# A change to a kernel

A Trainium2 kernel in raw Bass. Each change is traced through the code before it is run; then its result is given, and at the end why.

## The inputs

From the reference program:

~~~python
kernel_name = 'mk_flamingo_gated_d1_seqx_r4_0a0707'
~~~

The reference program's inputs, by name, type and shape:

~~~text
x: float32 [4, 1024, 256]
ctx_768: float32 [4, 154, 192]
mask_BxS2_bk0: bool [4, 154]
g_xattn: float32 [1]
g_ffn: float32 [1]
L0_xattn_W_q: float32 [256, 512]
L0_xattn_W_k: float32 [192, 512]
L0_xattn_W_v: float32 [192, 512]
L0_xattn_W_o: float32 [512, 256]
L0_xattn_b_o: float32 [256]
L0_ffn_gate_w: float32 [32, 256]
L0_ffn_e_bias: float32 [32]
L0_ffn_up_w: float32 [32, 128, 256]
L0_ffn_down_w: float32 [32, 256, 128]
L0_ffn_shared_up_w: float32 [512, 256]
L0_ffn_shared_down_w: float32 [256, 512]
~~~

## The kernel

This version passes the check below. Parts that the changes do not touch are left out, as marked.

~~~python
from contextlib import ExitStack
import concourse.bass as bass
from concourse import mybir
F32 = mybir.dt.float32
BF16 = mybir.dt.bfloat16
I32 = mybir.dt.int32
U32 = mybir.dt.uint32
U8 = mybir.dt.uint8
ALU = mybir.AluOpType
ACT = mybir.ActivationFunctionType
AX_X = mybir.AxisListType.X
P = 128
# ... lines 13 to 17 left out
N_TOK, D = 4096, 256
NB, J = 4, 154
NH, DH, INNER = 8, 64, 512
KC, MC = D // P, INNER // P
NE, NG, GE, TOPG, TOPK = 32, 8, 4, 4, 6
NT = N_TOK // P
TB = 4
# ... lines 25 to 31 stand in the diff
REGION = N_TOK + P
# ... lines 33 to 40 stand in the diff
Q_AT = PROB_AT + NCH * P
ATT_AT = Q_AT + MC * P
# ... lines 43 to 50 stand in the diff
AHEAD, STORE_LAG = 8, 15
R_ID, R_W, R_TO, R_BASE, ROW = D, D + TOPK, D + 2 * TOPK, D + 3 * TOPK, D + 3 * TOPK + 2
GAP, FULL = 5, 3
DVE_NORM = tuple(t for t in range(10, NT) if t % 4 in (2, 3))
ACT_NORM = tuple(t for t in range(10, NT) if t % 4 in (0, 1))
ROW_0 = DUMMY - TOPK * N_TOK
EARLY, EARLY_PAIRS, XT_EARLY = 10, 14, 16
SEG_END = (EARLY, EARLY, 12, 16, 20, 24, 28, 30, 31, NT)
NSEG = len(SEG_END)
NTAB = -(-NSEG // 4)
# ... lines 61 to 69 left out
LATE = [(i, s) for i in range(FULL, NBLK) for s in range(8) if i >= GAP or s >= 4][:-2 * TB]
SHARED_STEP = {10 + 11 * k // 3: task for k, task in enumerate(LATE)}
LAST = NBLK - 1
def flamingo_block(nc, x, x_t, ctx_t, mask, g_xattn, g_ffn, w_q, w_k, w_v, w_o, b_o, gate_t, e_bias,
# ... lines 74 to 76 left out
    rows = nc.dram_tensor("routed_rows", [DUMMY + NE * P + P, ROW], F32, kind="Internal").ap()
    parts = nc.dram_tensor("token_parts", [TOPK * N_TOK + N_TILES * P, D], F32, kind="Internal").ap()
    part_tiles = parts[0:TOPK * N_TOK, :].rearrange("(t p k) d -> t p (k d)", p=P, k=TOPK)
    with ExitStack() as ctx:
        def sb(name, shape, dt):
            return ctx.enter_context(nc.sbuf_tensor(name, shape, dt))
        def sem(name):
            return ctx.enter_context(nc.semaphore(name))
        ps = ctx.enter_context(nc.psum_tensor("ps", [P, 8, 512], F32))
        x_all = sb("x_all", [P, NT, D], F32)
        big = sb("big", [P, TAIL + 4 * TB * P + TB * ROW + 432], F32)
        xt_in = big[:, 0:V_AT].rearrange("p (t c n) -> p t c n", t=NT, c=KC)
        v_all = [big[:, V_AT + b * V_SIZE:V_AT + (b + 1) * V_SIZE] for b in range(NB)]
        k_all = big[:, K_AT:PROB_AT].rearrange("p (m n) -> p m n", m=MC)
        att_t = big[:, ATT_AT:ATT_AT + INNER]
        w_exp = big[:, 0:TAIL].rearrange("p (e n) -> p e n", e=NE)
        w_shared = sb("w_shared", [P, 2048], F32)
        up_sh = w_shared[:, 0:1024].rearrange("p (c s n) -> p c s n", c=KC, s=4)
        down_sh = w_shared[:, 1024:2048].rearrange("p (s n) -> p s n", s=4)
        gate_w = sb("gate_w", [P, KC, NE], F32)
# ... lines 97 to 102 left out
        bias_o = sb("bias_o", [P, D], F32)
# ... lines 104 to 106 left out
        ones_bf = sb("ones_bf", [P, P], BF16)
# ... lines 108 to 113 left out
        mask_bf = sb("mask_bf", [P, NB, J], BF16)
        mv2 = sb("mv2", [P, 2 * TB, 2], F32)
        rstd2 = sb("rstd2", [P, TB], F32)
        x_n1 = sb("x_n1", [P, 2, D], F32)
        x1t = sb("x1t", [P, KC, P], F32)
        mean_w = x1t[:, 1, :]
        q_t = [big[:, Q_AT:ATT_AT].rearrange("p (m n) -> p m n", m=MC),
               x_n1[:, :, :].rearrange("p a d -> p (a d)").rearrange("p (m n) -> p m n", m=MC)]
# ... lines 122 to 132 left out
        att = sb("att", [P, 3 * NCH * P], F32)
        prob = [att[:, 0:NCH * P], att[:, NCH * P:2 * NCH * P], big[:, PROB_AT:Q_AT]]
        x_n2c = att[:, 0:TB * ROW].rearrange("p (t d) -> p t d", t=TB)
        prob_t = att[:, 2 * NCH * P:3 * NCH * P]
# ... lines 137 to 139 left out
        x2t = [a.rearrange("p (c n) -> p c n", c=KC) for a in (
            hid_0[:, 0:1024], hid_0[:, 1024:2048], mid[:, 0:1024], mid[:, 1024:2048], mid[:, 2048:3072],
            mid[:, 12 * ROW:12 * ROW + 1024], mid[:, 12 * ROW + 1024:12 * ROW + 2048], att[:, 2816:3840])]
        sums = big[:, 0:N_LAST * TOPK * D].rearrange("p (r k d) -> p r k d", r=N_LAST, k=TOPK)
        parts_sb = [a.rearrange("p (k d) -> p k d", k=TOPK) for a in (
            big[:, TAIL:TAIL + TOPK * D], big[:, TAIL + TOPK * D:TAIL + 2 * TOPK * D],
            x_n2[:, :, :].rearrange("p t d -> p (t d)")[:, 0:TOPK * D])]
# ... lines 147 to 150 left out
        score, biased, key = [routing[:, i * P:(i + 1) * P].rearrange("p (t e) -> p t e", t=TB) for i in (1, 2, 3)]
# ... lines 152 to 162 left out
        y_sb = [hid_0[:, i * 512:(i + 1) * 512] for i in range(4)] + [
            hot[:, :, :, :].rearrange("p t k e -> p (t k e)")[:, 256:768],
            picked[:, :, :, :].rearrange("p t k e -> p (t k e)")[:, 0:512],
            x_n2[:, :, :].rearrange("p t d -> p (t d)")[:, TOPK * D:TOPK * D + 512],
            big[:, TAIL + 2 * TOPK * D:TAIL + 2 * TOPK * D + 512]]
        mask_u8 = picked[:, :, :, :].rearrange("p t k e -> p (t k e)")[:, 0:NB * J // 4].bitcast(U8)
# ... lines 169 to 196 left out
        wk, wv, wq, wo = [flat[:, i * 1024:(i + 1) * 1024].rearrange("p (c n) -> p c n", c=n)
                          for i, n in enumerate((2, 2, KC, MC))]
        ctx_w = mid[:, 0:2 * NB * WIN].rearrange("p (c b w) -> p c b w", c=2, b=NB)
# ... lines 200 to 214 left out
        s_ready = sem("constants_ready")
        s_tanh = sem("tanh_ready")
        s_mask = sem("mask_row_ready")
        s_wos = sem("output_weights_scaled")
        s_xb = sem("output_bias_added")
        s_mp = sem("map_psum")
        s_ma = sem("map_saved_by_act")
        s_mv = sem("map_saved_by_dve")
        s_var = sem("variance_taken")
        s_hq = sem("queries_and_heads_out_psum")
        s_q = sem("queries")
        s_sc = sem("scores_psum")
        s_half = sem("bank_1_writes_of_upper_rows")
        s_max = sem("max_ready")
        s_exp = sem("exp_ready")
        s_rs = sem("sum_inverted")
        s_pn = sem("prob_ready")
        s_pnv = sem("prob_ready_by_dve")
        s_pna = sem("prob_ready_by_act")
        s_ptp = sem("prob_t_first_and_rest_psum")
        s_pt = sem("prob_t")
        s_at = sem("heads_out_t")
        s_av = sem("attn_out_psum")
        s_x1 = sem("residual_ready")
# ... lines 239 to 276 left out
        s_pp = sem("parts_psum")
        s_fin = sem("tile_finished")
        s_st = sem("output_stored")
        norm_sets = [x_n2[:, 0:TB, :], x_n2[:, TB:2 * TB, :], x_n2b, x_n2c]
        def normed_blk(b):
            return norm_sets[b % 3 if b < NBLK - 1 else 3]
        def normed(t):
            return normed_blk(t // TB)[:, t % TB, :]
        def x2t_bank(b, j):
            return 5 if j == 0 else 6 if b < NBLK - 1 else 4
        def down_bank(t):
            return 4 if t >= NT - TB and t % 2 else 5
        def up_bank(i, s):
            return 4 if i < LAST else s
        def ring_row(p):
            return ring[:, p % AHEAD, :, :] if p % AHEAD < 6 else ring_end[:, p % AHEAD - 6, :, :]
        def xt(p):
            return xt_early[p % 2] if p < XT_EARLY else xt_late[:, p % 2, :]
        block = ctx.enter_context(nc.Block())
        def map_groups():
            for b in range(0, NB, 2):
                for m in range(MC):
# ... lines 299 to 304 left out
            return (g + 2) // 2 if eng == 0 else (g + 1) // 2
        @block.sync
        def _(sp):
            def load_x(i):
                sp.dma_start(x_all[:, 8 * i:8 * i + 8, :], x_tiles[:, 8 * i:8 * i + 8, :]).then_inc(s_x[i], 16)
            def load_x_t(i):
# ... lines 311 to 317 stand in the diff
            sp.dma_start(wv, w_v).then_inc(s_wv, 16)
            load_ctx(2)
            sp.dma_start(wq, w_q).then_inc(s_wq, 16)
            load_x(0)
            load_x_t(0)
            sp.dma_start(wo, w_o).then_inc(s_wo, 16)
# ... lines 324 to 326 left out
            sp.wait_ge(s_ready, 1)
            sp.dma_start(rows[DUMMY:DUMMY + NE * P, :].rearrange("(t p) d -> p t d", p=P),
                         pad_row[:].unsqueeze(1).broadcast_to([P, NE, ROW])).then_inc(s_zf, 16)
            sp.dma_start(w_shared[:], w_sh).then_inc(s_sh, 16)
            for i in range(2):
                sp.wait_ge(s_hq, NT // 2 * (i + 1))
                sp.dma_start(w_exp[:, 8 * i:8 * i + 8, :], w_moe[:, 8 * i:8 * i + 8, :]).then_inc(s_we[i], 16)
            sp.wait_ge(s_av, NT)
            sp.dma_start(w_exp[:, 16:NE, :], w_moe[:, 16:NE, :]).then_inc(s_we[2], 16)
            sp.wait_ge(s_end, 1)
            regs = [[sp.alloc_register(f"sp_row_{i}_{j}") for j in range(4)] for i in range(4)]
            def pad_ends(q):
                sp.load(regs[q % 4], end_i[0:1, 4 * q:4 * q + 4])
                for j in range(4):
                    at = sp.snap(regs[q % 4][j], min_val=0, max_val=DUMMY)
                    sp.dma_start(rows[bass.ds(at, P), :], pad_row[:]).then_inc(s_zf, 16)
            for q in range(5):
                pad_ends(q)
            for i in range(3):
                sp.wait_ge(s_sca[i], 16 * 24)
            sp.wait_ge(s_row, 1)
            sp.wait_ge(s_up, 4 * 4)
            def load_rows(p):
                if p % 2 == 0:
                    sp.load(regs[p // 2 % 4], row_i[0:1, 2 * p:2 * p + 4])
                if p >= AHEAD:
                    sp.wait_ge(s_rt, p - AHEAD + 1)
                    sp.wait_ge(s_pick, (p - AHEAD) // 2 + 1)
                for j in range(2):
                    at = sp.snap(regs[p // 2 % 4][p % 2 * 2 + j], min_val=0, max_val=DUMMY + NE * P)
                    sp.dma_start(ring_row(p)[:, j, :], rows[bass.ds(at, P), :]).then_inc(s_ld[p % AHEAD], 16)
            def store(t):
                sp.wait_ge(s_fin, t + 1)
                sp.dma_start(out_tiles[t], x_all[:, t, :]).then_inc(s_st, 16)
            for p in range(N_PAIRS):
                if p == 2048 // (2 * ROW):
                    pad_ends(6)
                    sp.wait_ge(s_up, 4 * 5)
# ... lines 365 to 368 left out
                if p == EARLY_PAIRS:
                    for i in range(3):
                        sp.wait_ge(s_sca[i], 16 * 24 * len(range(i, NBLK, 3)))
                    sp.wait_ge(s_zf, 16 * (NE + 1))
# ... lines 373 to 375 left out
            sp.wait_ge(s_ed, N_PAIRS)
            for i in range(N_LAST):
# ... lines 378 to 381 left out
                if t in SEG_END:
                    done = DONE[SEG_END.index(t) + 1] if t < SEG_END[-2] else N_PAIRS
                    for j in range(8):
                        sp.wait_ge(s_ys[j], 32 * -(-(done - j) // 8))
                sp.dma_start(sums[:, i, :, :].rearrange("p k d -> p (k d)"), part_tiles[NT - N_LAST + i]).then_inc(s_pl2[i], 16)
            sp.wait_ge(s_st, 16 * NT)
        @block.gpsimd
# ... lines 389 to 396 stand in the diff
            for r in range(3):
                nc.gpsimd.memset(norm_sets[r][:, :, R_BASE:ROW], 0.0)
            nc.gpsimd.memset(run[:], 0.0)
            nc.gpsimd.memset(group_2[:, :, NG:12], -BIG)
            nc.gpsimd.memset(masked[:, :, NE:NE + 2], -BIG)
            nc.gpsimd.memset(mean_w, 1.0 / D).then_inc(s_clr, 1)
# ... lines 403 to 408 left out
            def normalise(T):
                pool.wait_ge(s_rs, T + 1)
                p3 = prob[T % 3].rearrange("p (h j) -> p h j", h=NH)[:, :, 0:J]
                nc.gpsimd.tensor_tensor(p3, p3, rsum[:, T % 2, :].unsqueeze(2).broadcast_to([P, NH, J]),
                                        ALU.mult).then_inc(s_pn, 1)
            def scatter(i):
# ... lines 415 to 417 left out
                nc.gpsimd.indirect_dma_start(
                    rows, bass.IndirectOffsetOnAxis(ap=slots[:, t, k:k + 1], axis=0), normed(t), None
                ).then_inc(s_sca[t // TB % 3], 16)
            def slot_step(T, k):
                if k == 0:
                    pool.wait_ge(s_hq, T + 2)
                elif k == 1 and T < NT:
                    pool.wait_ge(s_sc, T + 1)
                elif k == 2:
                    pool.wait_ge(s_ptp, 2 * T - 3)
                elif k == 3:
                    pool.wait_ge(s_av, T - 2)
                elif k == 4:
                    pool.wait_ge(s_ptp, 2 * T - 2)
                elif k == 5:
                    pool.wait_ge(s_pt, 3 * T - 3)
# ... lines 434 to 448 left out
            pool.wait_ge(s_rk, NBLK - 1)
# ... lines 450 to 463 left out
            pool.wait_ge(s_x2p, NBLK)
            two_rows(first + 18)
            pool.wait_ge(s_lg, NBLK)
            two_rows(first + 20)
            pool.wait_ge(s_lt, NBLK)
# ... lines 469 to 475 left out
            pool.wait_ge(s_rk, NBLK)
# ... lines 477 to 500 left out
            for p in range(N_PAIRS):
# ... lines 502 to 505 left out
                for j in range(2):
                    nc.gpsimd.indirect_dma_start(
                        parts, bass.IndirectOffsetOnAxis(ap=place[:, p // 2 % 8, p % 2 * 2 + j:p % 2 * 2 + j + 1], axis=0),
                        y_sb[p % 8][:, j * D:(j + 1) * D], None,
                        bounds_check=bound, oob_is_err=False).then_inc(s_ys[p % 8], 16)
        @block.scalar
        def _(act):
            A = nc.scalar
            act.dma_start(gates[:, 0:1], g_xattn.partition_broadcast(P)).then_inc(s_const, 16)
            act.dma_start(gates[:, 1:2], g_ffn.partition_broadcast(P)).then_inc(s_const, 16)
            act.dma_start(cst[:], consts).then_inc(s_const, 16)
            act.dma_start(bias_o[:], b_o.partition_broadcast(P)).then_inc(s_const, 16)
            act.dma_start(bias_e[:], e_bias.partition_broadcast(P)).then_inc(s_const, 16)
            act.dma_start(gate_w[:], gate_t).then_inc(s_const, 16)
            act.dma_start(mask_u8, mask.rearrange("b j -> (b j)").partition_broadcast(P)).then_inc(s_mrow, 16)
            def save_q(T):
                act.wait_ge(s_hq, T + 1)
                A.activation(q_t[T % 2].rearrange("p m n -> p (m n)"), ps[:, 6, :], ACT.Copy).then_inc(s_q, 1)
            for g, (kind, b, n) in enumerate(groups):
                if g % 2:
                    continue
                bank = RING_BANKS[g % 7]
                act.wait_ge(s_mp, g + 1)
                if g == FIRST_Q + 3:
                    save_q(0)
                if g == 6:
                    act.wait_ge(s_const, 16 * 6)
                    A.activation(tanh_g[:], gates[:], ACT.Tanh).then_inc(s_tanh, 1)
                    act.drain()
                if g == 12:
                    act.wait_ge(s_wo, 16)
                    A.activation(wo, wo, ACT.Copy, scale=tanh_g[:, 0:1]).then_inc(s_wos, 1)
                if kind == "k":
# ... lines 539 to 545 stand in the diff
                if q == 0 and T >= 3:
                    act.wait_ge(s_ptp, 2 * T - 4)
                for i in range(BANK_H[q]):
                    h = BANK_0[q] + i
                    ins = A.activation(prob[T % 3][:, h * JP:h * JP + J], ps[:, q, i * J:(i + 1) * J], ACT.Exp,
                                       bias=nmax[:, T % 2, h:h + 1], scale=rstd1[:, T:T + 1], accum_out=esum[:, T % 2, h:h + 1])
                ins.then_inc(s_exp, 1)
            def normalise(T):
                act.wait_ge(s_rs, T + 1)
                for h in range(NH):
                    p1 = prob[T % 3][:, h * JP:h * JP + J]
                    ins = A.activation(p1, p1, ACT.Copy, scale=rsum[:, T % 2, h:h + 1])
                ins.then_inc(s_pna, 1)
            def save_prob_t(T, g):
                if g <= 1:
                    act.wait_ge(s_ptp, 2 * T + g + 1)
                if g == 0 and T >= 1:
                    act.wait_ge(s_hq, T + 4)
                n = 256 if g == 2 else 512
# ... lines 565 to 571 stand in the diff
                    act.wait_ge(s_dn, 2 * (i - 1))
                h = h_shared[i][:, s, :]
                A.activation(h, ps[:, s, :], ACT.Relu).then_inc(s_relu, 1)
                act.drain()
                A.activation(h, h, ACT.Square).then_inc(s_h, 1)
            def hidden_late(i, s):
                act.wait_ge(s_up, 4 * i + s + 1)
# ... lines 579 to 581 left out
                A.activation(h, ps[:, up_bank(i, s), :], ACT.Relu).then_inc(s_relu, 1)
                act.drain()
                A.activation(h, h, ACT.Square).then_inc(s_h, 1)
            def save_x2t(b, j):
                act.wait_ge(s_x2p, b + 1)
                if b == NBLK - 1:
                    act.wait_ge(s_av, NT)
                A.activation(x2t[b][:, :, 256 * j:256 * j + 256].rearrange("p c (t n) -> p c t n", t=2),
                             ps[:, x2t_bank(b, j), :].rearrange("p (t c n) -> p c t n", t=2, c=KC), ACT.Copy).then_inc(s_x2t, 1)
            def logits_exp(b):
# ... lines 592 to 594 left out
                A.activation(exp_t[:], ps[:, 5, 0:P], ACT.Exp, scale=-1.0).then_inc(s_le, 1)
            for T in range(NT + 3):
# ... lines 597 to 602 left out
                if T % 4 == 3 and T >= 7:
                    save_x2t((T - 7) // 4, 0)
                    save_x2t((T - 7) // 4, 1)
                    exps(T, 0)
                    save_prob_t(T - 2, 1)
                    save_prob_t(T - 2, 2)
                    exps(T, 1)
                    exps(T, 2)
# ... lines 611 to 621 stand in the diff
                    logits_exp((T - 7) // 4)
            act.wait_ge(s_av, NT)
            for i in range(2):
                for s in range(4):
                    hidden(i, s)
            save_x2t(7, 0)
            save_x2t(7, 1)
# ... lines 629 to 632 left out
            def save_rows_t(p):
# ... lines 634 to 638 left out
                A.activation(xt(p), ps[:, p % 2, :], ACT.Copy).then_inc(s_xts, 1)
            regs = [[act.alloc_register(f"act_exp_{i}_{j}") for j in range(4)] for i in range(2)]
            def copy_up(p):
# ... lines 642 to 647 left out
                for j in range(2):
                    e = act.snap(regs[p // 2 % 2][p % 2 * 2 + j], min_val=0, max_val=NE - 1)
                    ins = A.activation(w_up[p % 2][:, j, :], w_exp[:, bass.ds(e, 1), 0:256].rearrange("p a n -> p (a n)"), ACT.Copy)
                ins.then_inc(s_ewu, 1)
            def save_out(p):
# ... lines 653 to 658 left out
                for j in range(2):
                    ins = A.activation(y_sb[p % 8][:, j * D:(j + 1) * D], ps[:, 6, j * D:(j + 1) * D], ACT.Copy,
                                       scale=pair_w[:, p // 2 % 8, j, 0:1])
                ins.then_inc(s_ey[0], 1)
            def load_parts(t):
# ... lines 664 to 670 left out
                for k in range(0, TOPK, 2):
                    act.dma_start(parts_sb[t % 3][:, k:k + 2, :].rearrange("p k d -> p (k d)"),
                                  part_tiles[t][:, k * D:(k + 2) * D]).then_inc(s_pl[t % 3], 16)
# ... lines 674 to 692 left out
        def _(dve):
            V = nc.vector
            def newton(var, y, a, half, tmp):
                V.tensor_scalar(a, var, EPS, None, ALU.add)
                V.tensor_scalar(half, var, EPS, -0.5, ALU.add, ALU.mult)
# ... lines 698 to 702 left out
                for _ in range(3):
                    V.tensor_tensor(a, y, y, ALU.mult)
                    dve.drain()
                    V.tensor_tensor(a, a, half, ALU.mult)
# ... lines 707 to 709 left out
            def constants():
# ... lines 711 to 713 left out
                V.tensor_scalar(mask_bf[:].rearrange("p b j -> p (b j)"), mask_u8, -1.0, MASKED / DH, ALU.add, ALU.mult).then_inc(s_mask, 1)
# ... lines 715 to 726 left out
            def norm_in_scale(a, b):
                dve.drain()
                n = slice(a, b)
                newton(mv1[:, n, 1], rstd1[:, n], nwt[:, 0, n], nwt[:, 1, n], nwt[:, 2, n])
            for g, (kind, b, n) in enumerate(groups):
                if g % 2 == 0:
                    continue
                bank = RING_BANKS[g % 7]
                dve.wait_ge(s_mp, g + 1)
                if kind == "k":
# ... lines 737 to 743 stand in the diff
                    norm_in_scale(0, 4)
                if g == 7:
                    constants()
                if g == 11:
                    dve.wait_ge(s_wm, 1)
                    for c in range(KC):
                        ins = V.tensor_tensor(wq[:, c, :], wq[:, c, :], ps[:, 6, :], ALU.subtract)
                    ins.then_inc(s_wc, 1)
                    stats(4)
                    stats(6)
                    norm_in_scale(4, 8)
            def maxima(T, q):
                if q == 0:
                    dve.wait_ge(s_sc, T + 1)
                h, n = BANK_0[q], BANK_H[q]
                V.tensor_reduce(nmax[:, T % 2, h:h + n], ps[:, q, 0:n * J].rearrange("p (a j) -> p a j", a=n),
# ... lines 760 to 766 left out
            def normalise(T):
                p3 = prob[T % 3].rearrange("p (h j) -> p h j", h=NH)[:, :, 0:J]
                V.tensor_tensor(p3, p3, rsum[:, T % 2, :].unsqueeze(2).broadcast_to([P, NH, J]), ALU.mult).then_inc(s_pnv, 1)
            def residual_add(T):
                dve.wait_ge(s_av, T + 1)
                dve.wait_ge(s_xb, T + 1)
                V.tensor_tensor(x_all[:, T, :], ps[:, 7, 0:D], x_all[:, T, :], ALU.add).then_inc(s_x1, 1)
# ... lines 774 to 778 left out
            def norm_out(b):
                mv, y = mv2[:, b % 2 * TB:(b % 2 + 1) * TB, :], rstd2[:]
                a, half, tmp = [nwt[:, i, 0:TB] for i in range(3)]
# ... lines 782 to 784 left out
                V.tensor_scalar(half, mv[:, :, 1], EPS, -0.5, ALU.add, ALU.mult)
# ... lines 786 to 802 left out
                V.tensor_tensor(a, a, half, ALU.mult)
# ... lines 804 to 811 left out
                for _ in range(2):
                    V.tensor_tensor(a, y, y, ALU.mult)
                    dve.drain()
                    V.tensor_tensor(a, a, half, ALU.mult)
# ... lines 816 to 818 left out
                if 3 <= b < NBLK - 1:
                    dve.wait_ge(s_x2p, b - 2)
                    dve.wait_ge(s_sca[b % 3], 16 * 24 * (b // 3))
                for i in range(TB):
                    T = TB * b + i
                    V.tensor_scalar(normed(T)[:, 0:D], x_all[:, T, :], mv[:, i, 0:1], rstd2[:, i:i + 1],
                                    ALU.subtract, ALU.mult).then_inc(s_xn2, 1)
# ... lines 826 to 829 left out
            def add_late(t):
                dve.wait_ge(s_dn2, t - TB * FULL + 1)
                V.scalar_tensor_tensor(x_all[:, t, :], ps[:, down_bank(t), t % 2 * D:(t % 2 + 1) * D], tanh_g[:, 1:2], x_all[:, t, :],
                                       ALU.mult, ALU.add).then_inc(s_acc2, 1)
            first, other, low, chosen = [grp[:, i, :, :] for i in range(4)]
# ... lines 835 to 841 left out
            def router_groups():
# ... lines 843 to 848 left out
                V.tensor_tensor(low, mn[:, :, 0:16:2], mn[:, :, 1:16:2], ALU.max)
                dve.drain()
                V.tensor_tensor(other, other, low, ALU.max)
# ... lines 852 to 880 left out
            def router_slots(b):
                dve.wait_ge(s_rk, b + 1)
                V.tensor_tensor(key[:], ps[:, 5, 0:P].rearrange("p (t e) -> p t e", t=TB),
# ... lines 884 to 888 left out
                V.tensor_tensor(key[:], key[:], sel[:], ALU.mult)
                V.tensor_tensor(live, live, run_d[:], ALU.add)
                dve.drain()
                for i in range(TB):
                    V.max(best[:, i, :], key[:, i, :])
# ... lines 894 to 896 left out
                if TB * b + 3 in SEG_END:
                    seg = SEG_END.index(TB * b + 3) + 1
                    V.tensor_tensor(run[:, seg * NE:(seg + 1) * NE], live, sel[:, 3, :], ALU.subtract)
                if TB * b + 2 in SEG_END:
                    seg = SEG_END.index(TB * b + 2) + 1
                    V.tensor_tensor(run[:, seg * NE:(seg + 1) * NE], live, run_h[:], ALU.subtract)
                    if TB * b + 2 == EARLY:
                        V.tensor_tensor(run[:, (seg + 1) * NE:(seg + 2) * NE], live, run_h[:], ALU.subtract)
                if TB * (b + 1) in SEG_END[:-1]:
                    seg = SEG_END.index(TB * (b + 1)) + 1
                    V.tensor_copy(run[:, seg * NE:(seg + 1) * NE], live)
                V.tensor_tensor(hot[:], key[:].unsqueeze(2).broadcast_to([P, TB, TOPK, NE]),
# ... lines 909 to 982 left out
            V.tensor_tensor(tiles_bf[:], tiles_c[:, 0, :, :], tiles_c[:, 1, :, :], ALU.subtract)
            V.tensor_tensor(tiles_f, tiles_c[:, 0, :, :], tiles_c[:, 1, :, :], ALU.subtract).then_inc(s_til, 1)
# ... lines 985 to 990 left out
            V.tensor_tensor(excl[:], cum[:], tiles_f[:, :, 0], ALU.subtract)
            V.tensor_tensor(skip[:], tiles_c[:, 0, :, 0], cum[:], ALU.subtract)
            dve.drain()
            for a, (_, n) in enumerate(TABLES):
# ... lines 995 to 998 left out
            for a, (_, n) in enumerate(TABLES):
# ... lines 1000 to 1008 left out
            def pick_rows(q):
# ... lines 1010 to 1013 left out
                at = 2 * q % AHEAD
                r = (ring[:, at:at + 2, :, :] if at < 6 else ring_end).rearrange("p a j d -> p (a j) d")
# ... lines 1016 to 1031 left out
            def save_out(p):
# ... lines 1033 to 1038 left out
                V.tensor_tensor(y_sb[p % 8].rearrange("p (j d) -> p j d", j=2),
                                ps[:, 7, :].rearrange("p (j d) -> p j d", j=2),
                                w.unsqueeze(2).broadcast_to([P, 2, D]), ALU.mult).then_inc(s_ey[1], 1)
            def add_parts(t, step):
# ... lines 1043 to 1046 left out
                elif step == 1:
# ... lines 1048 to 1085 left out
            for i in range(2, N_LAST):
# ... lines 1087 to 1090 left out
                dve.drain()
                V.tensor_tensor(x_all[:, t, :], x_all[:, t, :], g[:, 0, :], ALU.add)
                dve.drain()
                dve.wait_ge(s_pp, i - 1)
                V.tensor_tensor(x_all[:, t, :], ps[:, t % 4, 0:D], x_all[:, t, :], ALU.add).then_inc(s_fin, 1)
        @block.tensor
        def _(pe):
            M = nc.tensor.matmul
            pe.wait_ge(s_ones, 1)
            for i in range(WARM):
                M(ps[:, 6, 0:P], ones_bf[:], ones_bf[:], start=True, stop=True)
            pe.wait_ge(s_clr, 1)
            pe.wait_ge(s_wk, 16)
            def queries(T):
                if T % 8 == 0:
                    pe.wait_ge(s_xt[T // 8], 16)
                if T >= 1:
                    pe.wait_ge(s_q, T)
                if T >= 9 and T % TB == 1:
                    pe.wait_ge(s_x2t, 2 * ((T - 9) // TB) + 2)
                for m in range(MC):
                    for c in range(KC):
# ... lines 1113 to 1118 stand in the diff
                    pe.wait_ge((s_ma, s_mv)[(g - 7) % 2], saved((g - 7) % 2, g - 7))
                if kind == "k":
# ... lines 1121 to 1138 stand in the diff
                    for c in range(KC):
                        ins = M(ps[:, 6, :], mean_w, wq[:, c, :], start=c == 0, stop=c == KC - 1)
                    ins.then_inc(s_wm, 1)
                if g == FIRST_Q + 2:
                    pe.wait_ge(s_wc, 1)
                    queries(0).then_inc(s_hq, 1)
            queries(1).then_inc(s_hq, 1)
            pe.wait_ge(s_ma, saved(0, len(groups) - 1))
            pe.wait_ge(s_mv, saved(1, len(groups) - 1))
            pe.wait_ge(s_mask, 1)
            def bank_free(T, q):
                if T >= 1:
                    pe.wait_ge(s_exp, 3 * T - 2 + q)
            def mask_row(b, q):
                r = slice(0, DH) if q == 0 else slice(DH, 2 * DH)
                return M(ps[:, q, 0:BANK_H[q] * J].rearrange("p (h j) -> p h j", j=J), ones_bf[r, :],
                         mask_bf[r, b:b + 1, :].broadcast_to([DH, BANK_H[q], J]), start=True, stop=False,
                         skip_group_check=True)
            def head(T, m, half):
                b = T // (NT // NB)
                h = HALVES[m][half]
                q = 0 if h < BANK_0[1] else 1 if h < BANK_0[2] else 2
                r = slice(half * DH, (half + 1) * DH)
                at = (h - BANK_0[q]) * J
                return M(ps[:, q, at:at + J], q_t[T % 2][r, m, :], k_all[r, m, b * J:(b + 1) * J], start=False, stop=True,
                         skip_group_check=True)
            def scores(T):
                b = T // (NT // NB)
                pe.wait_ge(s_q, T + 1)
# ... lines 1168 to 1180 left out
            def probs_t(T, g):
                if g == 0:
                    if T in DVE_NORM:
                        pe.wait_ge(s_pnv, DVE_NORM.index(T) + 1)
                    elif T in ACT_NORM:
                        pe.wait_ge(s_pna, ACT_NORM.index(T) + 1)
                    else:
                        pe.wait_ge(s_pn, T + 1)
                    if T >= 1:
# ... lines 1190 to 1222 stand in the diff
                    pe.wait_ge(s_pt, 3 * NT)
                elif b >= 1:
                    pe.wait_ge(s_rkr, b)
                for i in range(2):
                    T = TB * b + 2 * j + i
                    for c in range(KC):
                        ins = nc.tensor.transpose(ps[:, x2t_bank(b, j), i * 256 + c * P:i * 256 + (c + 1) * P],
                                                  normed(T)[:, c * P:(c + 1) * P], ident)
                if j == 1:
                    ins.then_inc(s_x2p, 1)
            def logits(b):
                pe.wait_ge(s_x2t, 2 * b + 2)
                for c in range(KC):
                    for i in range(TB):
                        ins = M(ps[i * NE:(i + 1) * NE, 5, 0:P], gate_w[:, c, :], x2t[b][:, c, i * P:(i + 1) * P],
                                start=c == 0, stop=c == KC - 1, skip_group_check=True)
# ... lines 1239 to 1242 left out
            def ranks(b):
# ... lines 1244 to 1247 left out
                M(o, tri_bf[:], sel[:], start=True, stop=False, skip_group_check=True)
                M(o, ones_bf[:], live.unsqueeze(1).broadcast_to([P, TB, NE]), start=False, stop=False, skip_group_check=True)
                for i in range(TB - 1):
                    ins = M(o[:, i + 1:TB, :], ones_bf[:], sel[:, i:i + 1, :].broadcast_to([P, TB - 1 - i, NE]),
                            start=False, stop=i == TB - 2, skip_group_check=True)
                ins.then_inc(s_rk, 1)
            def up(i, s):
# ... lines 1255 to 1257 left out
                if i == 0 and s == 3:
                    pe.wait_ge(s_pt, 3 * NT)
                if s == 0:
                    pe.wait_ge(s_x2t, 2 * i + 2)
                if i >= 1:
                    pe.wait_ge(s_relu, 4 * i + s - 3)
                for c in range(KC):
                    ins = M(ps[:, s, :], up_sh[:, c, s, :], x2t[i][:, c, :], start=c == 0, stop=c == KC - 1)
                ins.then_inc(s_up, 1)
            def down(i, h):
                if h == 0:
                    pe.wait_ge(s_h, 4 * i + 4)
                if i == 0:
                    pe.wait_ge((s_q, s_x1)[h], NT)
                else:
                    pe.wait_ge(s_acc, 2 * i - 1 + h)
                for t in (2 * h, 2 * h + 1):
                    for s in range(4):
                        ins = M(ps[:, 6 + h, t % 2 * D:(t % 2 + 1) * D], h_shared[i][:, s, t * P:(t + 1) * P], down_sh[:, s, :],
                                start=s == 0, stop=s == 3, skip_group_check=True)
                ins.then_inc(s_dn, 1)
            def up_late(i, s):
                if s == 0:
# ... lines 1281 to 1283 left out
                for c in range(KC):
                    ins = M(ps[:, up_bank(i, s), :], up_sh[:, c, s, :], x2t[i][:, c, :], start=c == 0, stop=c == KC - 1)
                ins.then_inc(s_up, 1)
            def down_late(t):
# ... lines 1288 to 1291 left out
                elif t > TB * FULL:
                    pe.wait_ge(s_acc2, t - TB * FULL)
                h = h_odd if t // TB == FULL else h_late
                for s in range(4):
                    ins = M(ps[:, down_bank(t), t % 2 * D:(t % 2 + 1) * D], h[:, s, t % TB * P:(t % TB + 1) * P], down_sh[:, s, :],
                            start=s == 0, stop=s == 3, skip_group_check=True)
                ins.then_inc(s_dn2, 1)
            for T in range(NT + 3):
                if T < NT:
                    scores(T)
                elif T == NT + 1:
                    for s in range(3):
                        up(0, s)
                elif T == NT + 2:
# ... lines 1306 to 1344 left out
            pe.wait_ge(s_slot, NBLK)
            for a, (s, n) in enumerate(TABLES):
                for i in range(2):
                    at = 2 * (i * NTAB + a)
                    M(ps[0:n, 4, at:at + 2], run[:, (s + 1 - i) * NE:(s + 1 - i) * NE + n], ones_bf[:, 0:2], start=True, stop=True,
                      skip_group_check=True)
            M(ps[:, 4, 32:32 + NE], ones_bf[:], live, start=True, stop=True, skip_group_check=True).then_inc(s_cnt, 1)
            down(2, 1)
            pe.wait_ge(s_til, 1)
            for a, (_, n) in enumerate(TABLES):
                at = 64 + 2 * a
                for i in range(a):
                    M(ps[0:n, 4, at:at + 2], ones_bf[:, 0:n], tiles_bf[:, i, :], start=i == 0, stop=False, skip_group_check=True)
                ins = M(ps[0:n, 4, at:at + 2], cst[0:n, C_CUM:C_CUM + n], tiles_f[0:n, a, :], start=a == 0, stop=True,
                        skip_group_check=True)
# ... lines 1360 to 1362 left out
            for a, (_, n) in enumerate(TABLES):
                pe.wait_ge(s_pst, a + 1)
                M(ps[:, 5, 0:N_TILES], skip_m[0:n, a * P:(a + 1) * P], inside[0:n, a, 0:N_TILES], start=a == 0,
                  stop=a == NTAB - 1, skip_group_check=True)
            for a, (_, n) in enumerate(TABLES):
                ins = M(ps[0:2, 5, 256:256 + N_TILES], cst[0:n, C_EXP:C_EXP + 2], inside[0:n, a, 0:N_TILES], start=a == 0,
                        stop=a == NTAB - 1, skip_group_check=True)
# ... lines 1370 to 1378 left out
            def rows_t(p):
# ... lines 1380 to 1382 left out
                for j in range(2):
                    for c in range(KC):
# ... lines 1385 to 1389 left out
            def expert_up(p):
# ... lines 1391 to 1394 left out
                for j in range(2):
                    for c in range(KC):
                        ins = M(ps[:, 2 + p % 2, j * P:(j + 1) * P], w_up[p % 2][:, j, c * P:(c + 1) * P],
                                xt(p)[:, j * 256 + c * P:j * 256 + (c + 1) * P],
                                start=c == 0, stop=c == KC - 1, skip_group_check=True)
                return ins
            def expert_down(p):
# ... lines 1402 to 1408 left out
                for j in range(2):
                    e = expert(p, j)
                    ins = M(ps[:, 6 + p % 2, j * D:(j + 1) * D], h_t[p % 3][:, j * P:(j + 1) * P],
                            w_exp[:, bass.ds(e, 1), 256:512].rearrange("p a n -> p (a n)"),
                            start=True, stop=True, skip_group_check=True)
# ... lines 1414 to 1435 left out
            for t in range(2, N_LAST):
                pe.wait_ge(s_pl2[t], 16)
                for k in range(2, TOPK):
                    ins = M(ps[:, t, 0:D], ident, sums[:, t, k, :], start=k == 2, stop=k == TOPK - 1)
# ... lines 1440 to 1442 left out
def kernel(x, ctx_768, mask_BxS2_bk0, g_xattn, g_ffn, L0_xattn_W_q, L0_xattn_W_k, L0_xattn_W_v, L0_xattn_W_o,
# ... lines 1444 to 1456 left out
    def by_halves(a):
        a = np.asarray(a, f32)
        return a.reshape(a.shape[0], NH, DH)[:, [h for pair in HALVES for h in pair], :].reshape(a.shape[0], -1)
    up, down = np.asarray(L0_ffn_up_w), np.asarray(L0_ffn_down_w)
    ups = up.transpose(2, 0, 1).reshape(KC, P, NE, P).transpose(1, 2, 0, 3).reshape(P, NE, 2 * P)
    downs = down.transpose(2, 0, 1)
    sup = np.asarray(L0_ffn_shared_up_w).reshape(4, P, KC, P).transpose(3, 2, 0, 1).reshape(P, -1)
    sdn = np.asarray(L0_ffn_shared_down_w).reshape(D, 4, P).transpose(2, 1, 0).reshape(P, -1)
# ... lines 1465 to 1478 left out
    arrays = {
        "x": x.reshape(-1, D),
        "x_t": x.reshape(NT, P, KC, P).transpose(3, 0, 2, 1),
        "ctx_t": by_rows(np.asarray(ctx_768).transpose(2, 0, 1).reshape(-1, NB * J), 2),
        "mask": np.asarray(mask_BxS2_bk0),
        "g_xattn": np.asarray(g_xattn), "g_ffn": np.asarray(g_ffn),
        "w_q": by_rows(by_halves(L0_xattn_W_q), KC), "w_k": by_rows(by_halves(L0_xattn_W_k), 2),
        "w_v": by_rows(L0_xattn_W_v, 2), "w_o": by_rows(L0_xattn_W_o, MC),
        "b_o": np.asarray(L0_xattn_b_o), "gate_t": by_rows(np.asarray(L0_ffn_gate_w).T, KC),
# ... lines 1488 to 1502 left out
~~~

## The check

Each version is built for the chip and then run in the instruction-level simulator with its race detector on. The run must end, and the outputs must be finite and agree with the reference within bounds. A version can fail by a data race, a semaphore race, a deadlock, NaN or inf, wrong values, a read of memory that it has not written, or a refusal by the build. The simulator fills memory that was never written with NaN and refuses most reads of bytes that still belong to an earlier tile. The race detector takes semaphore waits and drains, with what follows from them, as order. Queue order serves between TensorE's matmuls and transposes, except in the row-tile case below; on another engine it does not order a compute instruction's write after an earlier compute instruction's read, whatever the distance. It also counts as data races, when nothing orders them, two engines on one PSUM bank and 32-partition quadrant, reads included; two matmuls from different row tiles of one tiling mode into one bank and quadrant; and two Pool instructions in which different Q7 cores both read or both write the same 16 partitions, the cores being counted from each operand's start partition. A wait on an engine's compute instruction covers its earlier compute instructions. Most reads of SBUF or PSUM bytes last written under another tensor's name are refused, padding included.

## Change 1, to the kernel above

~~~diff
--- before.py
+++ after.py
@@ -25,7 +25,6 @@
 NBLK = NT // TB
 JP = 160
 NCH = NH * JP // P
-N_WIN = 8
 BANK_H = (3, 2, 3)
 BANK_0 = (0, 3, 5)
 HALVES = ((0, 4), (1, 5), (2, 6), (3, 7))
@@ -33,8 +32,8 @@
 N_TILES = 224
 N_PAIRS = N_TILES // 2
 DUMMY = NE * REGION
-WIN = P + J + P
-V_SIZE = N_WIN * P
+KEY_0, V_SIZE = 32, INNER + 2 * P
+WIN = KEY_0 + P + DH
 V_AT = NT * D
 K_AT = V_AT + NB * V_SIZE
 PROB_AT = K_AT + MC * NB * J
@@ -43,8 +42,11 @@
 TAIL = NE * 512
 RING_BANKS = (0, 1, 2, 3, 4, 5, 7)
 FIRST_Q = 11
-HEAD_ORDER = ((0, 0), (1, 1), (0, 1), (1, 2), (2, 2), (3, 3), (2, 3), (3, 4), (4, 5), (5, 6), (4, 6), (5, 7), (6, 7),
-              (7, 8), (6, 8), (7, 9))
+HEADS_BANK = (5, 7)
+CHUNKS = (1, 2, 3, 6, 7, 8, 0, 4, 5, 9)
+FULL_KEYS = ((0, 0, 0), (3, 4, P))
+LOWER_KEYS = ((0, 1, INNER), (1, 1, INNER + P), (2, 3, 2 * P), (1, 2, 3 * P))
+UPPER_KEYS = ((2, 2, 2 * P), (1, 1, 3 * P), (2, 3, INNER), (3, 3, INNER + P))
 C_EYE, C_IOTA, C_BASE, C_TRI, C_CUM, C_TILE, C_EXP, C_SEG, C_PAD, C_DST = 0, 128, 160, 192, 320, 448, 672, 673, 674, 675
 C_UP = C_DST + TB * TOPK
 WARM = 56
@@ -311,7 +313,7 @@
                 sp.dma_start(xt_in[:, 8 * i:8 * i + 8, :, :], x_t[:, 8 * i:8 * i + 8, :, :]).then_inc(s_xt[i], 16)
             def load_ctx(b):
                 for c in range(2):
-                    sp.dma_start(ctx_w[:, c, b:b + 2, P:P + J],
+                    sp.dma_start(ctx_w[:, c, b:b + 2, KEY_0:KEY_0 + J],
                                  ctx_t[:, c, b * J:(b + 2) * J].rearrange("p (b j) -> p b j", b=2)).then_inc(s_ctx[b // 2], 16)
             load_ctx(0)
             sp.dma_start(wk, w_k).then_inc(s_wk, 16)
@@ -389,8 +391,8 @@
         def _(pool):
             nc.gpsimd.memset(ones_bf[:], 1.0).then_inc(s_ones, 1)
             for c in range(2):
-                nc.gpsimd.memset(ctx_w[:, c, :, 0:P], 0.0)
-                nc.gpsimd.memset(ctx_w[:, c, :, P + J:WIN], 0.0)
+                nc.gpsimd.memset(ctx_w[:, c, :, 0:KEY_0], 0.0)
+                nc.gpsimd.memset(ctx_w[:, c, :, KEY_0 + J:WIN], 0.0)
             for r in range(3):
                 nc.gpsimd.memset(prob[r].rearrange("p (h j) -> p h j", h=NH)[:, :, J:JP], 0.0)
             nc.gpsimd.memset(pad_row[:], 0.0)
@@ -539,7 +541,8 @@
                     A.activation(k_all[:, n, 2 * b * J:2 * (b + 1) * J], ps[:, bank, 0:2 * J], ACT.Copy,
                                  scale=DH ** -0.5).then_inc(s_ma, 1)
                 else:
-                    A.activation(v_all[b][:, 512 * n:512 * n + 512], ps[:, bank, :], ACT.Copy).then_inc(s_ma, 1)
+                    w = 2 * P if n else INNER
+                    A.activation(v_all[b][:, INNER * n:INNER * n + w], ps[:, bank, 0:w], ACT.Copy).then_inc(s_ma, 1)
             def exps(T, q):
                 if q < 2:
                     act.wait_ge(s_max, 2 * T + q + 1)
@@ -565,7 +568,8 @@
                 A.activation(prob_t[:, 512 * g:512 * g + n], ps[:, 3 + g % 2, 0:n], ACT.Copy).then_inc(s_pt, 1)
             def save_heads(T):
                 act.wait_ge(s_hq, T + 5)
-                A.activation(att_t, ps[:, 7, :], ACT.Copy).then_inc(s_at, 1)
+                A.activation(att_t.rearrange("p (a n) -> p a n", a=2), ps[:, HEADS_BANK[0]:HEADS_BANK[1] + 1:2, D:2 * D],
+                             ACT.Copy).then_inc(s_at, 1)
             def hidden(i, s):
                 act.wait_ge(s_up, 4 * i + s + 1)
                 if s == 0 and i >= 2:
@@ -611,11 +615,15 @@
                 else:
                     if T < NT:
                         exps(T, 0)
-                        exps(T, 1)
-                        exps(T, 2)
+                        if T % 4 != 1:
+                            exps(T, 1)
                     if 2 <= T < NT + 2:
                         save_prob_t(T - 2, 1)
                         save_prob_t(T - 2, 2)
+                    if T < NT:
+                        if T % 4 == 1:
+                            exps(T, 1)
+                        exps(T, 2)
                 if T - 1 in ACT_NORM:
                     normalise(T - 1)
                 if T % 4 == 3 and T >= 7:
@@ -737,7 +745,8 @@
                     V.tensor_scalar(k_all[:, n, 2 * b * J:2 * (b + 1) * J], ps[:, bank, 0:2 * J], DH ** -0.5, None,
                                     ALU.mult).then_inc(s_mv, 1)
                 else:
-                    V.tensor_copy(v_all[b][:, 512 * n:512 * n + 512], ps[:, bank, :]).then_inc(s_mv, 1)
+                    w = 2 * P if n else INNER
+                    V.tensor_copy(v_all[b][:, INNER * n:INNER * n + w], ps[:, bank, 0:w]).then_inc(s_mv, 1)
                 if g == 5:
                     stats(0)
                     stats(2)
@@ -1113,6 +1122,27 @@
                         ins = M(ps[:, 6, m * P:(m + 1) * P], wq[:, c, m * P:(m + 1) * P], xt_in[:, T, c, :],
                                 start=c == 0, stop=c == KC - 1, skip_group_check=True)
                 return ins
+            def two_heads(h, c):
+                return wv[:, c, :].rearrange("p (g n) -> p g n", g=2)[:, :, h * DH:(h + 1) * DH]
+            def map_half(b, bank, half, h, key, at, c):
+                return M(ps[half * DH:(half + 1) * DH, bank, at:at + P], ctx_w[:, c, b, KEY_0 + key:KEY_0 + key + DH], two_heads(h, c),
+                         start=c == 0, stop=c == 1, skip_group_check=True)
+            def values_map(b, bank):
+                for h, key, at in ((0, 0, 0), (3, KEY_0, P)):
+                    for c in range(2):
+                        M(ps[:, bank, at:at + P], ctx_w[:, c, b, KEY_0 + key:KEY_0 + key + P], two_heads(h, c), start=c == 0,
+                          stop=c == 1, skip_group_check=True)
+                for h, low, high, at in ((2, DH, 0, 2 * P), (1, KEY_0 + DH, KEY_0, 3 * P)):
+                    for c in range(2):
+                        map_half(b, bank, 0, h, low, at, c)
+                        ins = map_half(b, bank, 1, h, high, at, c)
+                return ins
+            def ends_map(b, bank):
+                for h, key, at in ((0, P, 0), (1, -KEY_0, P)):
+                    for c in range(2):
+                        map_half(b, bank, 0, h, key, at, c)
+                        ins = map_half(b, bank, 1, h + 2, key, at, c)
+                return ins
             for g, (kind, b, n) in enumerate(groups):
                 bank = RING_BANKS[g % 7]
                 if g >= 7:
@@ -1121,18 +1151,12 @@
                     if n == 0:
                         pe.wait_ge(s_ctx[b], 32)
                     for c in range(2):
-                        ins = M(ps[:, bank, 0:2 * J], wk[:, c, n * P:(n + 1) * P], ctx_w[:, c, 2 * b:2 * b + 2, P:P + J],
+                        ins = M(ps[:, bank, 0:2 * J], wk[:, c, n * P:(n + 1) * P], ctx_w[:, c, 2 * b:2 * b + 2, KEY_0:KEY_0 + J],
                                 start=c == 0, stop=c == 1)
                 else:
                     if b == 0 and n == 0:
                         pe.wait_ge(s_wv, 16)
-                    for w in range(4 * n, 4 * n + 4):
-                        h, ch = w // 2, (w + 1) // 2
-                        win = P + ch * P - h * JP
-                        for c in range(2):
-                            ins = M(ps[:, bank, w % 4 * P:(w % 4 + 1) * P], ctx_w[:, c, b, win:win + P],
-                                    wv[:, c, :].rearrange("p (g n) -> p g n", g=2)[:, :, h * DH:(h + 1) * DH],
-                                    start=c == 0, stop=c == 1, skip_group_check=True)
+                    ins = (ends_map if n else values_map)(b, bank)
                 ins.then_inc(s_mp, 1)
                 if g == FIRST_Q - 2:
                     pe.wait_ge(s_wq, 16)
@@ -1190,33 +1214,51 @@
                         pe.wait_ge(s_pt, 3 * T)
                 elif g == 2:
                     pe.wait_ge(s_pt, 3 * T + 1)
-                for c in range(4 * g, min(4 * g + 4, NCH)):
-                    ins = nc.tensor.transpose(ps[:, (3, 4, 3)[g], c % 4 * P:(c % 4 + 1) * P],
+                for i in range(4 * g, min(4 * g + 4, NCH)):
+                    c = CHUNKS[i]
+                    ins = nc.tensor.transpose(ps[:, (3, 4, 3)[g], i % 4 * P:(i % 4 + 1) * P],
                                               prob[T % 3][:, c * P:(c + 1) * P], ident)
                 if g != 1:
                     ins.then_inc(s_ptp, 1)
+            def head_piece(T, q, rows, piece, start, stop=False):
+                h, c, at = piece
+                n, at = CHUNKS.index(5 * q + c) * P, at + q * DH
+                return M(ps[h % 2 * DH:(h % 2 + 1) * DH, HEADS_BANK[q], D + h // 2 * P:D + (h // 2 + 1) * P],
+                         v_all[T // (NT // NB)][rows, at:at + DH], prob_t[rows, n:n + P], start=start, stop=stop, skip_group_check=True)
             def heads_out(T):
-                b = T // (NT // NB)
-                if T >= 1:
-                    pe.wait_ge(s_x1, T)
-                for i, (h, c) in enumerate(HEAD_ORDER):
-                    if i in (0, 7, 13):
-                        pe.wait_ge(s_pt, 3 * T + (0, 7, 13).index(i) + 1)
-                    at = (h % 4 + c % 5) * P + h // 4 * DH
-                    ins = M(ps[h % 2 * DH:(h % 2 + 1) * DH, 7, h // 2 * P:(h // 2 + 1) * P], v_all[b][:, at:at + DH],
-                            prob_t[:, c * P:(c + 1) * P], start=c * P <= h * JP, stop=(c + 1) * P >= h * JP + J,
-                            skip_group_check=True)
+                every, lower, upper = slice(0, P), slice(0, DH), slice(DH, P)
+                pe.wait_ge(s_pt, 3 * T + 1)
+                head_piece(T, 0, lower, LOWER_KEYS[0], True)
+                head_piece(T, 0, lower, LOWER_KEYS[1], True)
+                head_piece(T, 1, upper, UPPER_KEYS[1], True)
+                pe.wait_ge(s_pt, 3 * T + 2)
+                head_piece(T, 1, upper, UPPER_KEYS[0], True)
+                for i in (2, 3):
+                    head_piece(T, 0, lower, LOWER_KEYS[i], False)
+                    head_piece(T, 1, upper, UPPER_KEYS[i], False)
+                for i in range(2):
+                    head_piece(T, 0, every, FULL_KEYS[i], False)
+                pe.wait_ge(s_pt, 3 * T + 3)
+                for i in range(2):
+                    head_piece(T, 1, every, FULL_KEYS[i], False)
+                for i in range(4):
+                    head_piece(T, 1, lower, LOWER_KEYS[i], False, True)
+                    ins = head_piece(T, 0, upper, UPPER_KEYS[i], False, True)
                 ins.then_inc(s_hq, 1)
             def attn_out(T):
                 pe.wait_ge(s_at, T + 1)
                 if T == 0:
                     pe.wait_ge(s_wos, 1)
+                else:
+                    pe.wait_ge(s_x1, T)
                 for m in range(MC):
                     ins = M(ps[:, 7, 0:D], att_t[:, m * P:(m + 1) * P], wo[:, m, :], start=m == 0, stop=m == MC - 1,
                             skip_group_check=True)
                 ins.then_inc(s_av, 1)
             def normed_2_t(b, j):
                 pe.wait_ge(s_xn2, TB * b + 2 * j + 2)
+                if j == 0 and b < NBLK - 1:
+                    pe.wait_ge(s_at, TB * b + 5)
                 if j == 1 and b < NBLK - 1:
                     pe.wait_ge(s_q, min(TB * b + 9, NT))
                 elif j == 1:
~~~

### Trace

1. The diff, hunk by hunk.
- Constants: `N_WIN` goes; `KEY_0=32`, `V_SIZE=768`, `WIN=224`. `K_AT`, `PROB_AT`, `Q_AT` and `ATT_AT` move down in `big`.
- `HEAD_ORDER` goes; `HEADS_BANK=(5,7)`, `CHUNKS` and three piece tables come.
- sync and gpsimd: context starts at column 32 of each `ctx_w` window, and the zero margins follow.
- scalar and vector value copies: 512 columns, then 256.
- `save_heads`: reads banks 5 and 7, columns 256:512.
- scalar loop: `exps(T,2)`, and for T%4==1 `exps(T,1)`, move behind `save_prob_t`.
- tensor: `values_map`, `ends_map`, permuted probability chunks, new `heads_out`; the `s_x1` wait moves to `attn_out`; `normed_2_t` gains an `s_at` wait.

2. Space in `big`. `V_AT`=8192, `K_AT`=8192+4·768=11264, `PROB_AT`=11264+2464=13728, `Q_AT`=15008, `ATT_AT`=15520, end 16032. `TAIL` is 16384, so everything lies under the last part of `w_exp`. The load of `w_exp[:, 16:NE, :]` starts at column 8192 behind `sp.wait_ge(s_av, NT)`, after `attn_out(31)`, the last reader of `att_t`. The first two loads end at 8191, inside `xt_in`, as before. Closed.

3. Does each value row meet its key? Head h of a half starts at 160h. Chunk 0 row r is key r of head 0: `(0,0,0)`. Chunk 4 row r is 512+r−480=32+r: `(3, KEY_0, P)`. Chunk 3 lower is head 2 key 64+r, and chunk 2 upper is head 2 key r: `(2, DH, 0, 2*P)`. Chunk 2 lower is head 1 key 96+r, and chunk 1 upper is head 1 key 32+r: `(1, KEY_0+DH, KEY_0, 3*P)`. In `ends_map`, chunk 1 lower is head 0 key 128+r, and chunk 3 upper is head 2 key 128+r; key −32+r serves head 1 (chunk 1 lower) and head 3 (chunk 3 upper). Window indices run from 0 (32−32) to 32+128+63=223, inside `WIN`=224. Columns 0:32 and 186:224 are zeroed. All agree.

4. Are pieces missing? Head 0: full 0 and lower 1. Head 1: lower 1, upper 1, lower 2. Head 2: upper 2, lower 3, upper 3. Head 3: upper 3, full 4. These cover all 154 keys of each. Chunk positions: stage 1 holds 1,2,3,6; stage 2 holds 7,8,0,4; stage 3 holds 5,9. The first three pieces use chunks 1,1,6. Stage 2 uses 7,3,2,8,8,0,4. The last stage uses 5,9 and older chunks. Every read follows its `s_pt` wait.

5. Written bits. In bank 5, starts are head 0 (partitions 0-63) and head 1 (64-127). In bank 7, they are local head 1 (64-127) and local head 2 (0-63). Each is the first write of its quadrants in that bank, and later columns find clear bits and overwrite. The Trainium skill's PSUM page gives this rule per bank and quadrant. `map_half` alternates between quadrant pairs, so neither half clears the other. The 256 end columns are written on all partitions. Closed.

6. Row tiles. In bank 5 the lower pieces are followed by full ones, head 0 on partitions 0-63 and head 3 on 64-127, and then by upper ones. In bank 7: upper, full on both halves, lower. Two different 64-row tiles never follow each other into one bank and quadrant without a full-height matmul between. No fault is found here.

7. `save_heads` layout: `att_t` column 256q + 128(h//2), partitions 64(h%2). This equals m=2q+h//2, the old order, and `w_o` fits. ScalarE may read PSUM. Closed.

8. Bank 7 against VectorE. `attn_out(T-1)` writes `ps[:, 7, 0:D]`; `residual_add(T-1)` waits `s_av >= T`, reads `ps[:, 7, 0:D]` and increments `s_x1` to T. The old `heads_out(T)` began with `pe.wait_ge(s_x1, T)`. That also fixes the tensor queue's order: `attn_out(T-1)` stands before `heads_out(T)`, otherwise the passing code would wait for ever. The part of the tensor loop that places them is unchanged. Now the wait stands in `attn_out(T)`, which needs `s_at >= T+1` and so follows `heads_out(T)`. Can `heads_out(T)` write bank 7 while `residual_add(T-1)` reads it?

9. Numbers for T=4. `attn_out(3)` raises `s_av` to 4 and VectorE may start `residual_add(3)` in bank 7. `heads_out(4)` waits `s_pt >= 13`, and its third matmul, `head_piece(4, 1, upper, UPPER_KEYS[1], True)`, writes bank 7, partitions 64-127, columns 256:384. Value 13 comes from `save_prob_t(4, 0)`, which waits `s_ptp >= 9` and `s_hq >= 8` (the `heads_out(3)` level). Neither wait follows `residual_add(3)`. `probs_t(4, 2)` waits for the same `s_pt` value 13, and `queries` waits on `s_q`, `s_xt` and `s_x2t`. No printed wait names `s_x1` on this path.

10. Could an indirect order close it? ScalarE does wait on `s_max` in `exps`. In loop turn T+2, `exps(T+2, 0)` stands ahead of `save_prob_t(T, 1)`, so at most the second stage, `s_pt >= 3T+2`, inherits VectorE's maxima of that turn. `save_prob_t(T, 0)` is called in the left-out lines 597 to 602, ahead of that. `residual_add(T-1)` needs `attn_out(T-1)`, which the pool's waits (`s_ptp` 2T−3, `s_av` T−2, `s_ptp` 2T−2) place between the first and last transposes of the same turn. Maxima of earlier turns therefore do not cover it. The VectorE loop and the middle of `scores` are left out, so a hidden wait cannot be excluded.

11. Do disjoint columns help? No. The skill's PSUM page states that two engines in one bank and quadrant collide at any address, and the check counts this. The T=31 tile meets the same pair.

12. Bank 5. `heads_out` now writes it while ScalarE reads transposes and `exp_t` input there and VectorE reads ranks in `router_slots`. At T%4==3, `queries` waits for `s_x2t`, covering the transposes. The printed `s_rkr` wait belongs to `normed_2_t` of a later block, and `heads_out` has none. The lines around `ranks` are left out, so this is a second possible collision only.

13. Deadlock. `normed_2_t(b,0)` waits `s_at >= 4b+5`, i.e. `save_heads(4b+4)`, which needs `heads_out(4b+4)` of turn 4b+6. `save_x2t(b)` belongs to turn 4b+7, so this is satisfiable. `attn_out(T)` on `s_x1 >= T` needs only the previous tile. `save_prob_t(T-2, 1)` does not depend on the moved `exps(T, 2)`. No cycle appears in the printed lines.

14. Weighing. The arithmetic, key tables, written bits and space agree. The removed `s_x1` wait leaves bank 7 with a TensorE write and a VectorE read on the same quadrants and no printed order between them, in every steady turn. Bank 5 against the router is a weaker second. The forecast is a PSUM bank conflict reported by the race detector, with the left-out loop lines the only thing that could rescue it.

Verdict before the run: it fails with a data race (chance of passing: 17 in 100).

### Result

The version failed with a data race.

~~~text
PsumBankConflict: PSUM bank conflict (core 0): PE WRITE(ps) and the earlier PE WRITE(ps) both use PSUM bank 7, partitions 0-31, and nothing orders them: the earlier instruction is PE instruction #243 and engine PE is only synchronized with PE instructions through #229. PSUM collision: two Tensor Engine matmuls from different row tiles (stationary operands at SBUF partitions 64 and 0, tiling mode 64x64) write the same PSUM bank quadrant (partitions 0-63 and 0-63) without ordering. The PE array runs different row tiles of one tiling mode concurrently; on trn2 this is NRT error 1004 (PSUM_COLLISION) at 4 or more fp32 columns per matmul and silently wrong sums at 1-2 columns.
Prior Instruction I-10802 :  PE Matmult out=[dt.float32@ps_set+3968:[[4096, 64], [1, 128]]] in=[dt.float32@att_set+248960:[[3840, 64], [1, 128]], dt.float32@big_set+1286720:[[19968, 64], [1, 64]]] start_tensor_calc=False stop_tensor_calc=False tile_size=(64, 64) tile_position=(64, 0) 
Current Instruction I-10810 :  PE Matmult out=[dt.float32@ps_set+3840:[[4096, 64], [1, 128]]] in=[dt.float32@att_set+2944:[[3840, 64], [1, 128]], dt.float32@big_set+8768:[[19968, 64], [1, 64]]] start_tensor_calc=False stop_tensor_calc=True tile_size=(64, 64) tile_position=(0, 0) 
~~~

## Trying a fix

Prior I-10802 is `head_piece(T, 1, upper, UPPER_KEYS[2], False)`: att column 3200 is chunk slot 5, chunk 8, and ps 3968 is bank 7, column 384. Current I-10810 is `head_piece(T, 1, lower, LOWER_KEYS[0], False, True)`: slot 3, bank 7, column 256. Both write partitions 0-63, from SBUF rows 64 and 0. Full-height matmuls between them create no order; the detector knows completion through #229 only, not #243. Bank 5 has the mirror slip, lower before upper. The new `heads_out` set it off. The last loop needs a wait on a PE increment following the second-stage half-height pieces; one covers both banks. Separately, steps 8 to 10 hold: moving `s_x1` leaves stage one's bank 7 write unordered against `residual_add(T-1)`, so that wait must return before the pieces.

~~~diff
--- before.py
+++ after.py
@@ -228,4 +228,5 @@
         s_sc = sem("scores_psum")
         s_half = sem("bank_1_writes_of_upper_rows")
+        s_hrow = sem("first_half_row_pieces_of_heads")
         s_max = sem("max_ready")
         s_exp = sem("exp_ready")
@@ -1228,4 +1229,6 @@
             def heads_out(T):
                 every, lower, upper = slice(0, P), slice(0, DH), slice(DH, P)
+                if T >= 1:
+                    pe.wait_ge(s_x1, T)
                 pe.wait_ge(s_pt, 3 * T + 1)
                 head_piece(T, 0, lower, LOWER_KEYS[0], True)
@@ -1236,5 +1239,6 @@
                 for i in (2, 3):
                     head_piece(T, 0, lower, LOWER_KEYS[i], False)
-                    head_piece(T, 1, upper, UPPER_KEYS[i], False)
+                    ins = head_piece(T, 1, upper, UPPER_KEYS[i], False)
+                ins.then_inc(s_hrow, 1)
                 for i in range(2):
                     head_piece(T, 0, every, FULL_KEYS[i], False)
@@ -1242,4 +1246,5 @@
                 for i in range(2):
                     head_piece(T, 1, every, FULL_KEYS[i], False)
+                pe.wait_ge(s_hrow, T + 1)
                 for i in range(4):
                     head_piece(T, 1, lower, LOWER_KEYS[i], False, True)
~~~

`s_hrow` rises once per tile, so `T + 1` covers every earlier half-height piece in banks 5 and 7 before the row tiles swap. The next tile follows through `s_hq` and `s_pt`. The returned `s_x1` wait stood there in the passing kernel, and no printed line makes `residual_add(T-1)` depend on `heads_out(T)`. One semaphore is added. The remaining risk is bank 5 against router reads whose order rests on left-out lines; the front wait likely covers most of it. Chance of passing: 71 in 100.

The patched version failed with a data race.

~~~text
PsumBankConflict: PSUM bank conflict (core 0): Activation READ(ps) and the earlier PE WRITE(ps) both use PSUM bank 5, partitions 0-31, and nothing orders them: the earlier instruction is PE instruction #527 and engine Activation is only synchronized with PE instructions through #518. Two engines may not access one 2048-byte PSUM bank within the same 32-partition quadrant at the same time, reads included and whether or not their bytes overlap (here partitions 0-63 on PE and 0-127 on Activation): the bank is one single-ported RAM per partition and the hardware does not arbitrate. On trn2 the NEFF runs to completion and NRT reports TRAINIUM_NC_ERROR_TYPE_PSUM_COLLISION (NRT_EXEC_COMPLETED_WITH_ERR, code 1004), a colliding read can return corrupted data and a colliding Activation or DVE write is mostly dropped; measured for every pairing of a PE write, an Activation read or write and a DVE read or write in one block, clean across quadrants and across banks. Order the two with a semaphore wait, or put them on different banks. (neuron-cc's scheduler fences such pairs, in a pass concourse d
~~~

### A second try, on top of the first

The run shows that the first fault is gone and another, hidden by it, now shows: trace step 12's bank 5. The message is cut at its end. Counting matmuls from the warm-up, turn 7 likely reaches #518 with `logits(0)`; `heads_out(5)` follows, and its ninth piece, `FULL_KEYS[0]` of half 0, is #527, bank 5, partitions 0-63. `logits_exp(0)` reads `ps[:, 5, 0:P]` after the logits only. `HEADS_BANK = (5, 7)` set it off. A wait on `s_le` would order this read alone; the later router reads rest on left-out lines. Returning half 0 to bank 7 removes them all. Sharing that bank, the row tiles then need two waits: half 0's lower pieces before any upper, and every upper before half 1's lower pieces.

~~~diff
--- before.py
+++ after.py
@@ -43,5 +43,4 @@
 RING_BANKS = (0, 1, 2, 3, 4, 5, 7)
 FIRST_Q = 11
-HEADS_BANK = (5, 7)
 CHUNKS = (1, 2, 3, 6, 7, 8, 0, 4, 5, 9)
 FULL_KEYS = ((0, 0, 0), (3, 4, P))
@@ -570,6 +569,5 @@
             def save_heads(T):
                 act.wait_ge(s_hq, T + 5)
-                A.activation(att_t.rearrange("p (a n) -> p a n", a=2), ps[:, HEADS_BANK[0]:HEADS_BANK[1] + 1:2, D:2 * D],
-                             ACT.Copy).then_inc(s_at, 1)
+                A.activation(att_t, ps[:, 7, :], ACT.Copy).then_inc(s_at, 1)
             def hidden(i, s):
                 act.wait_ge(s_up, 4 * i + s + 1)
@@ -1225,5 +1223,5 @@
                 h, c, at = piece
                 n, at = CHUNKS.index(5 * q + c) * P, at + q * DH
-                return M(ps[h % 2 * DH:(h % 2 + 1) * DH, HEADS_BANK[q], D + h // 2 * P:D + (h // 2 + 1) * P],
+                return M(ps[h % 2 * DH:(h % 2 + 1) * DH, 7, q * D + h // 2 * P:q * D + (h // 2 + 1) * P],
                          v_all[T // (NT // NB)][rows, at:at + DH], prob_t[rows, n:n + P], start=start, stop=stop, skip_group_check=True)
             def heads_out(T):
@@ -1232,22 +1230,22 @@
                     pe.wait_ge(s_x1, T)
                 pe.wait_ge(s_pt, 3 * T + 1)
-                head_piece(T, 0, lower, LOWER_KEYS[0], True)
-                head_piece(T, 0, lower, LOWER_KEYS[1], True)
-                head_piece(T, 1, upper, UPPER_KEYS[1], True)
+                for i in range(4):
+                    ins = head_piece(T, 0, lower, LOWER_KEYS[i], i < 2)
+                ins.then_inc(s_hrow, 1)
                 pe.wait_ge(s_pt, 3 * T + 2)
-                head_piece(T, 1, upper, UPPER_KEYS[0], True)
-                for i in (2, 3):
-                    head_piece(T, 0, lower, LOWER_KEYS[i], False)
+                for i in range(2):
+                    head_piece(T, 0, every, FULL_KEYS[i], False)
+                pe.wait_ge(s_hrow, 2 * T + 1)
+                for i in range(4):
+                    head_piece(T, 0, upper, UPPER_KEYS[i], False, True)
+                for i in range(4):
                     ins = head_piece(T, 1, upper, UPPER_KEYS[i], False)
                 ins.then_inc(s_hrow, 1)
-                for i in range(2):
-                    head_piece(T, 0, every, FULL_KEYS[i], False)
                 pe.wait_ge(s_pt, 3 * T + 3)
                 for i in range(2):
                     head_piece(T, 1, every, FULL_KEYS[i], False)
-                pe.wait_ge(s_hrow, T + 1)
+                pe.wait_ge(s_hrow, 2 * T + 2)
                 for i in range(4):
-                    head_piece(T, 1, lower, LOWER_KEYS[i], False, True)
-                    ins = head_piece(T, 0, upper, UPPER_KEYS[i], False, True)
+                    ins = head_piece(T, 1, lower, LOWER_KEYS[i], False, True)
                 ins.then_inc(s_hq, 1)
             def attn_out(T):
~~~

Heads again use only bank 7, behind the same `s_x1` wait as in the passing kernel, so router readers of bank 5 meet no head write. The two starts clear both quadrant pairs once; other columns overwrite on first touch. Stage one uses chunks 1, 2, 3; stage two adds 0, 4, 6, 7, 8; stage three 5, 9. `s_hrow` rises twice per tile. The reordered exponentials in later turns remain the main risk. Chance of passing: 85 in 100.

The patched version passed the check.

The run confirms the order of row tiles in bank 7 and, with the heads out of bank 5, the end of that conflict; it was not run on a chip. The patch cures both, but gives up the two-bank split, the alternation of lower and upper pieces between the banks and the later place of the `s_x1` wait. The first try's hope that the front wait "likely covers most of" the risk in bank 5 was wrong: its run had that wait and still met the conflict there. The need for the front `s_x1` wait was not tested alone. "steps 8 to 10 hold" overstates it: step 10 left a hidden wait open, so that part was a guess at left-out lines, as was turn 7. `attn_out` still repeats the `s_x1` wait, which the front of `heads_out` now covers. `normed_2_t` keeps an `s_at` wait that the passing kernel did not have.

## Why change 1 failed

Queue order does not serve across row tiles of one tiling mode that write one bank and quadrant, a rule of the check; the Trainium skill's PSUM page puts this synchronisation on software. Before the change every matmul of `heads_out` was full-height, and none wrote bank 5. Bank 5 adds a second rule: another engine's read needs order against TensorE writes in the same quadrant, at any column. The first message names error 1004 for row tiles that run concurrently; with four full-height matmuls between this pair, harm on a chip is unclear.

The trace in hindsight. The forecast was right, but by another cause than the first one reported: steps 8 to 11 and 14 put TensorE against VectorE in bank 7 first. Step 6 met the real place and dismissed it: "No fault is found here." Its order of pieces is correct, but full-height matmuls give no order between row tiles 64 and 0.

Step 12 named the second fault, ScalarE's reads in bank 5 for `exp_t`, yet step 14 ranked it the weaker doubt; the first try's run bore it out. Its doubt about `router_slots` stays unsettled, since the patched version takes the heads out of bank 5.

The lost `s_x1` wait is not tested: the first run stopped at T=0, and both tries put the wait back at the front of `heads_out`. Steps 8, 10 and 12 rested partly on left-out loop lines.

To carry over. When a change splits a contraction into 64-row pieces, list per PSUM bank and quadrant the row tile of each write of one tiling mode, and require that a semaphore wait, its own or one already on the path, or an explicit drain orders the two wherever it turns from one to the other; full-height matmuls between them do not give that order. When it also moves output to another bank, list every engine that reads or writes that bank and what orders it against the moved writes.
